# A change to a kernel

A Trainium2 kernel in raw Bass. Each change is traced through the code before it is run; then its result is given, and at the end why.

## The inputs

The reference program's inputs, by name, type and shape:

~~~text
L0_attn_a_x: float32 [16, 256, 128]
L0_attn_a_Wq: float32 [128, 128]
L0_attn_a_bq: float32 [128]
L0_attn_a_Wk: float32 [128, 128]
L0_attn_a_bk: float32 [128]
L0_attn_a_Wv: float32 [128, 128]
L0_attn_a_bv: float32 [128]
L0_attn_b_w_tor: float32 [128, 128]
L0_attn_b_b_tor: float32 [128]
L0_attn_b_in_proj_w: float32 [384, 128]
L0_attn_b_in_proj_b: float32 [384]
L0_attn_b_out_w: float32 [128, 128]
L0_attn_b_out_b: float32 [128]
L0_ffn_Wr: float32 [128, 8]
L0_ffn_Wg: float32 [8, 128, 512]
L0_ffn_Wu: float32 [8, 128, 512]
L0_ffn_Wd: float32 [8, 512, 128]
~~~

## The kernel

This version passes the check below. Parts that the changes do not touch are left out, as marked.

~~~python
from contextlib import ExitStack
import numpy as np
import concourse.bass as bass
from concourse import mybir
F32 = mybir.dt.float32
F32R = mybir.dt.float32r
BF16 = mybir.dt.bfloat16
I32 = mybir.dt.int32
U32 = mybir.dt.uint32
ALU = mybir.AluOpType
ACT = mybir.ActivationFunctionType
X = mybir.AxisListType.X
P = 128
ROWS, POSITIONS, D = 16, 256, 128
TOKENS = ROWS * POSITIONS
TILES = TOKENS // P
HEADS, HD = 16, 8
SCALE = 1.0 / float(np.sqrt(np.float32(HD)))
EPS = 1e-5
BATCH = 4
TB = BATCH * P
QUADS = TILES // BATCH
PAIRS = TILES // 2
EXPERTS, HIDDEN, TOPK = 8, 512, 2
CHUNKS = HIDDEN // P
DEPTH_SCALE = float(1.0 / np.sqrt(12))
REGION = TOKENS + P
STEPS = 71
# ... lines 29 to 36 stand in the diff
    p = np.arange(P)
    c[:, C_IDENT:C_UPPER] = np.eye(P)
    c[:, C_UPPER:C_BIAS] = p[:, None] < p[None, :]
    key = np.arange(32)
    same = (p[:, None] // 16) % 2 == key[None, :] // 16
    turn = (key[None, :] % 16 - p[:, None] % 16) % 16
    near = (turn == 0).astype(np.float32) + (turn == 1) + (turn == 15)
    c[:, C_BIAS:C_EYE] = np.where(same, near, np.float32(-1e30))
    c[:, C_EYE:C_EXPERT] = p[:, None] % 32 == key[None, :]
    c[:, C_EXPERT:C_BASE] = np.arange(EXPERTS)
# ... lines 47 to 55 stand in the diff
        self.sem, self.per = sem, per
    def start(self, eng):
        eng.sem_inc(self.sem, 2 * self.per)
    def wait(self, eng, n, part=None):
        eng.wait_ge(self.sem, n * self.per + (2 * self.per + (self.per if part is None else part)))
    def before(self, eng, n, back):
        eng.wait_ge(self.sem, n * self.per + (3 - back) * self.per)
def settle(k, eng):
    eng.sem_inc(k.idle, 1)
def emptied(eng, sem, n, s, per):
    if s >= 2:
        eng.wait_ge(sem, (n - s % 2) * (per // 2))
# ... lines 68 to 78 left out
def allocate(nc, ctx):
    k = Kernel()
    k.nc = nc
    def sb(name, shape, dt=F32):
        return ctx.enter_context(nc.sbuf_tensor(name, shape, dt))
    k.idle = ctx.enter_context(nc.semaphore("idle"))
    k.used = []
    k.clearing = set()
    def sem(name):
        num = next(n for n in nc.free_semaphores if n not in k.clearing)
        k.used.append(nc.alloc_semaphore(name, num=num))
        return k.used[-1]
    k.sem = sem
    k.wide = [ctx.enter_context(nc.psum_tensor(f"wide{i}", [P, 1024], F32)) for i in range(4)]
    k.bank = [k.wide[i // 2][:, i % 2 * 512:(i % 2 + 1) * 512] for i in range(8)]
    k.stream = sb("stream", [P, TILES, ROW])
    k.const = sb("const", [P, C_END])
    k.ident = k.const[:, C_IDENT:C_UPPER]
    k.upper = sb("upper", [P, P], BF16)
# ... lines 98 to 104 stand in the diff
    k.region = sb("region", [P, EXPERTS], BF16)
    k.wv = [sb("wv_a", [P, D]), sb("wv_b", [P, D])]
    k.wout = sb("wout", [P, D])
    k.wr = sb("wr", [P, EXPERTS])
    k.cols = sb("cols", [P, 4])
    k.rows = sb("rows", [P, D])
# ... lines 111 to 115 left out
def setup(k, d):
    nc = k.nc
    weighed, loaded, staged, folded, bias_there, bias_spread, bias_folded, cleared, evened, summed, parted = (
        k.sem(f"setup_{x}") for x in (
# ... lines 120 to 122 left out
    with ExitStack() as ctx:
        sb = lambda name, shape: ctx.enter_context(nc.sbuf_tensor(f"setup_{name}", shape, F32))
        raw = sb("raw", [P, 6, D])
        cols = sb("cols", [P, 6])
# ... lines 127 to 134 left out
        block = ctx.enter_context(nc.Block(no_gpsimd_drain=True))
# ... lines 136 to 141 left out
        def _(sp):
            for dst, src in first:
                sp.dma_start(dst, src).then_inc(weighed, 16)
            for dst, src in fixed:
                sp.dma_start(dst, src).then_inc(loaded, 16)
            sp.wait_ge(staged, 2)
            for j in range(SPARE):
                sp.dma_start(d.routed[EXPERTS * REGION + j * P:EXPERTS * REGION + (j + 1) * P, :],
                             spare[:, j, :]).then_inc(cleared, 16)
            sp.wait_ge(loaded, 16 * len(fixed))
            sp.wait_ge(cleared, 16 * SPARE)
        @block.tensor
        def _(pe):
            pe.wait_ge(weighed, 16 * len(first))
            nc.tensor.matmul(psF[:, 0:3 * D], raw[:, TORUS, :], raw[:, Q:V + 1, :], start=True, stop=True)
            for j, w in enumerate((Q, K, V)):
                last = nc.tensor.matmul(psB[:, j:j + 1], raw[:, w, :], cols[:, TORUS:TORUS + 1], start=True, stop=True)
            last.then_inc(folded, 1)
            pe.wait_ge(evened, 1)
            nc.tensor.matmul(psE[:, 0:EXPERTS], even[:, :], wr[:, :], start=True, stop=True).then_inc(summed, 1)
            pe.wait_ge(bias_spread, 1)
            nc.tensor.matmul(psB[:, P:2 * P], spread[:, :], k.wout[:, :], start=True, stop=True).then_inc(bias_folded, 1)
        @block.vector
        def _(dve):
# ... lines 166 to 171 left out
                last = nc.vector.memset(empty[:, :, D + 2:ROW], 0.0)
            last.then_inc(staged, 1)
            nc.vector.memset(k.offset[:, :], 0.0)
            dve.wait_ge(weighed, 16 * len(first))
# ... lines 176 to 187 stand in the diff
            nc.vector.tensor_tensor(bias[:, :], psB[:, 2:3], cols[:, V:V + 1], ALU.add).then_inc(bias_there, 1)
            nc.vector.tensor_tensor(k.cols[:, 3:4], psB[:, 1:2], cols[:, K:K + 1], ALU.add).then_inc(bias_there, 1)
# ... lines 190 to 196 stand in the diff
                                  psF[:, 2 * D:3 * D].rearrange("p (i g e) -> p g i e", g=4, e=HD))
            dve.wait_ge(summed, 1)
            nc.vector.tensor_tensor(k.wr[:, :], wr[:, :], psE[:, 0:EXPERTS], ALU.subtract)
            dve.wait_ge(bias_folded, 1)
            nc.vector.tensor_tensor(row[:, :], row[:, :], psB[:, P:2 * P], ALU.add).then_inc(parted, 1)
# ... lines 202 to 214 left out
def crossed(ap, n, tiles):
    return ap.rearrange("(s b m t) c -> m b s (t c)", s=ROWS, b=8, t=tiles)[bass.ds(n, 1)].rearrange("m b s x -> (m b) s x")
def make_table(k, dve, r, ps):
    nc = k.nc
    links = [0]
    def then(ins):
        ins.then_inc(r.table_sem, 1)
        links[0] += 1
        dve.wait_ge(r.table_sem, links[0])
    dve.wait_ge(r.totals, 1)
    then(nc.vector.tensor_copy(r.count_i[:, :], ps[:, 0:EXPERTS]))
    then(nc.vector.tensor_scalar(r.tiles_i[:, :], r.count_i[:, :], P - 1, None, ALU.add))
    then(nc.vector.tensor_scalar(r.tiles_i[:, :], r.tiles_i[:, :], 7, None, ALU.arith_shift_right))
    then(nc.vector.tensor_copy(r.tiles_f[:, :], r.tiles_i[:, :]))
    nc.vector.tensor_scalar(r.jump[:, :], r.tiles_f[:, :], -float(P), float(REGION), ALU.mult, ALU.add)
    then(nc.vector.tensor_tensor_scan(r.upto[:, :], r.tiles_f[:, :], k.tails[:, 0, 0:EXPERTS], 0.0, ALU.add, ALU.add))
    steps = k.const[:, C_STEP:C_ROOT]
    wide = [P, STEPS, EXPERTS]
# ... lines 233 to 238 stand in the diff
    nc.vector.tensor_copy(k.table[:, 0:STEPS, 0], r.row_f[0:1, :])
    nc.vector.memset(r.capped, 0.0)
    then(nc.vector.memset(k.table[:, STEPS:, 0], 0))
    then(nc.vector.tensor_scalar(r.capped[:, BEHIND:BEHIND + STEPS], k.step_expert[0:1, :], float(EXPERTS - 1), None, ALU.min))
    nc.vector.scalar_tensor_tensor(k.table[:, :, 1], r.capped[:, 0:STEPS + BEHIND], float(EXPERTS),
                                   r.capped[:, BEHIND:STEPS + 2 * BEHIND], ALU.mult, ALU.add)
def counted(k, tag, *names):
    return [k.sem(f"{tag}_{x}") for x in names]
def first_layer(k, d):
    nc = k.nc
    tag = "la"
    BLK = 64
# ... lines 251 to 253 left out
    scored, peaked, shifted, flat, risen, mixed, mixed_copied, flipped, inverted, divided, based, summed = counted(
# ... lines 255 to 257 left out
     seen_there, ranked, spotted, placed) = counted(
        k, tag, "stat2", "moments2", "rooted2", "part_rooted2", "normed2", "turned2", "copied2", "logits", "taken", "topped",
        "indexed", "hot", "picked", "seen", "ranked", "spotted", "placed")
    (staged0, staged1, staged2, staged3, weights_high, weights_low, wd_loaded, sent, kept, tails, totals, table_sem, gap, gap_scaled, risen2, cleared,
     o_cleared, weighed) = counted(
# ... lines 263 to 266 left out
    psP, psO, psX = k.bank[4:6], k.bank[6], k.bank[7]
    EARLY = {-4: (0,), -2: (1,), -1: (2, 3), 1: (4, 5), 2: (6, 7)}
    with ExitStack() as ctx:
        sb = lambda name, shape, dt=F32: ctx.enter_context(nc.sbuf_tensor(f"{tag}_{name}", shape, dt))
        two = lambda name, shape, dt=F32: [sb(f"{name}{u}", shape, dt) for u in range(2)]
        each = lambda name, shape: [sb(f"{name}{c}", shape) for c in range(QUADS)]
        stats, mom, root_in, rstd, nmr = (each(x, s) for x, s in (
# ... lines 274 to 276 left out
        norm = sb("norm", [P, BATCH, D])
# ... lines 278 to 284 left out
        side = sb("side", [P, TB])
# ... lines 286 to 290 left out
        hot = two("hot", [P, BATCH, TOPK, EXPERTS])
        both = two("both", [P, BATCH + 1, EXPERTS], BF16)
        spot = sb("spot", [P, BATCH, TOPK, EXPERTS])
        place = sb("place", [P, TILES, TOPK], U32)
        less, rise, total = (two(x, [P, BATCH]) for x in ("less", "rise", "total"))
        stage = [sb(f"stage{u}", [P, HIDDEN]) for u in range(4)]
# ... lines 297 to 302 stand in the diff
        block = ctx.enter_context(nc.Block(no_gpsimd_drain=True))
        @block.sync
        def _(sp):
            def weight(s):
                if s >= 4:
                    sp.wait_ge(weights_low, s - 3)
                sp.dma_start(stage[s % 4][:, :], (d.wg, d.wu)[s % 2][s // 2, :, :]).then_inc(staged[s % 4], 16)
            def keep(c):
                sp.wait_ge(summed, 2 * c + 2)
                sp.dma_start(d.kept[c * TB:(c + 1) * TB, :].rearrange("(t p) c -> p t c", p=P),
                             k.stream[:, c * BATCH:(c + 1) * BATCH, 0:D]).then_inc(kept, 16)
            for s in range(4):
                weight(s)
            for p in range(2 * QUADS + 4):
                c = p // 2
                if 2 * p + 4 < 2 * EXPERTS:
                    weight(2 * p + 4)
                    weight(2 * p + 5)
                if p < EXPERTS:
                    sp.dma_start(k.wd[:, p, :, :], d.wd[p, :, :].rearrange("(j p) c -> p j c", p=P)).then_inc(wd_loaded, 16)
                if p % 2 and 0 <= c - 1 < QUADS:
                    keep(c - 1)
            sp.wait_ge(table_sem, 1)
            for e in range(0, EXPERTS, 2):
                end = sp.value_load(r.count_i[0:1, e:e + 1], min_val=0, max_val=TOKENS)
                sp.dma_start(d.routed[bass.ds(end + e * REGION, P), :], k.tails[:, e, :]).then_inc(tails, 16)
            sp.wait_ge(tails, 16 * EXPERTS)
            sp.wait_ge(kept, 16 * QUADS)
            sp.wait_ge(wd_loaded, 16 * EXPERTS)
        @block.gpsimd
        def _(pool):
            for u in range(2):
                last = nc.gpsimd.memset(stand[u][:, :, :, :, :], 0.0)
            last.then_inc(cleared, 1)
            pool.wait_ge(cleared, 1)
            def root1(c):
                pool.wait_ge(moments, c + 1)
                nc.gpsimd.tensor_scalar(root_in[c][:, 0, :], mom[c][:, :, 1], EPS, None, ALU.add)
                nc.gpsimd.tensor_scalar(root_in[c][:, 1, :], mom[c][:, :, 0], -1.0, None, ALU.mult).then_inc(part_rooted, 1)
# ... lines 342 to 345 left out
                nc.gpsimd.tensor_tensor(nmr[c][:, :], root_in[c][:, 1, :], rstd[c][:, :], ALU.mult).then_inc(rooted, 1)
            def root2(c):
                u = c % 2
                pool.wait_ge(moments2, c + 1)
                rows = k.stream[:, c * BATCH:(c + 1) * BATCH, :]
                nc.gpsimd.tensor_scalar(root_in2[u][:, 0, :], mom2[u][:, :, 1], EPS, None, ALU.add)
                nc.gpsimd.tensor_scalar(root_in2[u][:, 1, :], mom2[u][:, :, 0], -1.0, None, ALU.mult).then_inc(part_rooted2, 1)
# ... lines 353 to 356 left out
                nc.gpsimd.tensor_tensor(rows[:, :, D + 5], root_in2[u][:, 1, :], rows[:, :, D + 4], ALU.mult).then_inc(rooted2, 1)
            def bias_values(c):
                pool.wait_ge(normed, c + 1)
                tile = k.stream[:, c * BATCH:(c + 1) * BATCH, 0:D]
                nc.gpsimd.tensor_tensor(tile, tile, k.rows[:, :].unsqueeze(1).to_broadcast([P, BATCH, D]), ALU.add)\
                    .then_inc(based, 1)
# ... lines 363 to 367 left out
            def dispatch(t):
                if t % BATCH == 0:
                    pool.wait_ge(placed, t // BATCH + 1)
                for j in range(TOPK):
                    pool.indirect_dma_start(d.routed[:, :], bass.IndirectOffsetOnAxis(ap=place[:, t, j:j + 1], axis=0),
                                            k.stream[:, t, :], None).then_inc(sent, 16)
# ... lines 374 to 392 left out
            pool.wait_ge(sent, 16 * TOPK * TILES)
        @block.tensor
        def _(pe):
            pe.wait_ge(o_cleared, 1)
# ... lines 397 to 424 left out
            def turn_x2(c):
                pe.wait_ge(summed, 2 * c + 2)
# ... lines 427 to 543 left out
        def _(dve):
# ... lines 545 to 651 left out
            def weigh(c):
# ... lines 653 to 656 left out
                nc.vector.reciprocal(total[u][:, :], total[u][:, :]).then_inc(weighed, 1)
# ... lines 658 to 689 left out
        def _(act):
# ... lines 691 to 699 left out
            def out_xT(c):
# ... lines 701 to 703 left out
                nc.scalar.activation(xT[c % 2][:, :], psP[0], ACT.Copy).then_inc(copied, 1)
            def out_q(c):
# ... lines 706 to 708 left out
                nc.scalar.activation(qT[:, :], psX, ACT.Identity, bias=k.cols[:, 0:1]).then_inc(q_out, 1)
# ... lines 710 to 727 left out
            def out_x2T(c):
# ... lines 729 to 731 left out
                nc.scalar.activation(x2T[:, :], psP[0], ACT.Copy).then_inc(copied2, 1)
            def rise_up(p, gp, w):
# ... lines 734 to 736 left out
                nc.scalar.activation(probT[p % 2][gp][w][:, :], psP[w], ACT.Exp).then_inc(risen, 1)
            def out_side(p):
# ... lines 739 to 741 left out
                nc.scalar.activation(side[:, :], psO, ACT.Copy).then_inc(mixed_copied, 1)
# ... lines 743 to 748 left out
            act.wait_ge(cleared, 2)
# ... lines 750 to 779 left out
            for e in range(1, EXPERTS, 2):
                end = act.value_load(r.count_i[0:1, e:e + 1], min_val=0, max_val=TOKENS)
                act.dma_start(d.routed[bass.ds(end + e * REGION, P), :], k.tails[:, e, :]).then_inc(tails, 16)
def second_layer(k, d):
    nc = k.nc
    tag = "lb"
    BLK = 32
    (stat, moments, rooted, part_rooted, normed, turned, copied, q_ready, q_out, k_ready, k_out, v_ready, v_out) = counted(
        k, tag, "stat", "moments", "rooted", "part_rooted", "normed", "turned", "copied", "q_ready", "q_out", "k_ready",
        "k_out", "v_ready", "v_out")
# ... lines 790 to 810 stand in the diff
        stats2, mom2, root_in2 = (two(x, s) for x, s in (
            ("stats2", [P, BATCH, 6]), ("mom2", [P, BATCH, 2]), ("root_in2", [P, BATCH])))
        norm = sb("norm", [P, BATCH, D])
        xT, qT = two("xT", [P, TB]), sb("qT", [P, TB])
        x2T = sb("x2T", [P, TB])
        kz = two("kz", [P, 4, TB])
        stand = two("stand", [P, BATCH, 4, 4, 4 * (HD + 1)])
# ... lines 818 to 821 left out
        side = sb("side", [P, TB])
# ... lines 823 to 828 left out
        hot = two("hot", [P, BATCH, TOPK, EXPERTS])
        both = two("both", [P, BATCH + 1, EXPERTS], BF16)
        spot = sb("spot", [P, BATCH, TOPK, EXPERTS])
        place = sb("place", [P, TILES, TOPK], U32)
        less, rise, total = (two(x, [P, BATCH]) for x in ("less", "rise", "total"))
# ... lines 834 to 839 stand in the diff
        block = ctx.enter_context(nc.Block(no_gpsimd_drain=True))
        def probT(c, gp, w):
            if w == 0:
                return (probT00, probT10)[gp]
# ... lines 844 to 862 stand in the diff
            for u in range(2):
                last = nc.gpsimd.memset(stand[u][:, :, :, :, :], 0.0)
            last.then_inc(cleared, 1)
            pool.wait_ge(cleared, 1)
            def root1(c):
# ... lines 868 to 870 left out
                nc.gpsimd.tensor_scalar(root_in[u][:, 1, :], mom[u][:, :, 0], -1.0, None, ALU.mult).then_inc(part_rooted, 1)
# ... lines 872 to 877 left out
                nc.gpsimd.tensor_tensor(nmr[u][:, :], root_in[u][:, 1, :], rstd[u][:, :], ALU.mult).then_inc(rooted, 1)
            def root2(c):
                u = c % 2
                pool.wait_ge(moments2, c + 1)
                nc.gpsimd.tensor_tensor(k.stream[:, c * BATCH:(c + 1) * BATCH, D + 4], root_in2[u][:, :],
                                        k.const[:, C_ROOT:C_TOKEN].to_broadcast([P, BATCH]), ALU.pow).then_inc(rooted2, 1)
            def dispatch(t):
                c = t // BATCH
                if t % BATCH == 0:
                    pool.wait_ge(placed, c + 1)
# ... lines 888 to 892 left out
                for j in range(TOPK):
                    pool.indirect_dma_start(d.routed[:, :], bass.IndirectOffsetOnAxis(ap=place[:, t, j:j + 1], axis=0),
                                            k.stream[:, t, :], None).then_inc(sent, 16)
# ... lines 896 to 907 left out
            pool.wait_ge(sent, 16 * TOPK * TILES)
        @block.tensor
        def _(pe):
# ... lines 911 to 915 left out
            pe.wait_ge(o_cleared, 1)
# ... lines 917 to 945 left out
            def turn_x2(c):
                pe.wait_ge(summed, c + 1)
# ... lines 948 to 995 left out
            def turn(c, gp, w):
# ... lines 997 to 1007 left out
                elif w == 0:
                    if c >= 2:
                        pe.wait_ge(summed, c - 1)
# ... lines 1011 to 1042 left out
            def turn_back(c):
                pe.wait_ge(divided, 2 * c + 2)
                pe.wait_ge(risen, min(4 * (c + 2) + 1, 4 * QUADS))
                if c == QUADS - 1:
                    pe.wait_ge(summed, c)
                for t in range(BATCH):
                    last = nc.tensor.transpose(psP[0][:, t * P:(t + 1) * P], mix[c % 2][:, t, :], k.ident)
                last.then_inc(back, 1)
            def map_out(c):
                pe.wait_ge(back_copied, c + 1)
# ... lines 1053 to 1057 left out
                last.then_inc(mapped, 1)
# ... lines 1059 to 1103 left out
        @block.vector
        def _(dve):
            nc.vector.memset(psO, 0.0).then_inc(o_cleared, 1)
            nc.vector.memset(both[0][:, BATCH, :], 0.0)
            dve.wait_ge(cleared, 1)
            for u in range(2):
# ... lines 1110 to 1128 stand in the diff
                    dve.wait_ge(rooted, c - 1)
                for t in range(BATCH):
                    last = nc.vector.bn_aggr(mom[u][:, t, :], stats[u][:, t, :])
                last.then_inc(moments, 1)
            def measure2(c):
                u = c % 2
                dve.wait_ge(summed, c + 1)
# ... lines 1136 to 1145 left out
                nc.vector.tensor_scalar(root_in2[u][:, :], mom2[u][:, :, 1], EPS, None, ALU.add).then_inc(moments2, 1)
# ... lines 1147 to 1158 left out
            def divide(c, w):
# ... lines 1160 to 1163 left out
                nc.vector.reciprocal(inverse, out[:, :, :, HD]).then_inc(inverted, 1)
                dve.wait_ge(inverted, o + 1)
                if c >= 2:
                    dve.wait_ge(back, c - 1)
                nc.vector.tensor_tensor(mix[c % 2][:, 2 * w:2 * w + 2, :].rearrange("p t (i g e) -> p (t i) g e", g=4, e=HD),
                                        out[:, :, :, 0:HD], inverse.unsqueeze(3).to_broadcast([P, 8, 4, HD]), ALU.mult)\
                    .then_inc(divided, 1)
# ... lines 1171 to 1177 stand in the diff
                    .then_inc(taken, 1)
            def route(c):
                u = c % 2
                dve.wait_ge(taken, c + 1)
# ... lines 1182 to 1190 left out
                nc.vector.tensor_tensor(
                    hot[u][:, :, :, :], index[:, :, 0:TOPK].unsqueeze(3).to_broadcast([P, BATCH, TOPK, EXPERTS]),
                    number.unsqueeze(1).unsqueeze(1).to_broadcast([P, BATCH, TOPK, EXPERTS]), ALU.is_equal).then_inc(hot_there, 1)
# ... lines 1194 to 1197 left out
                nc.vector.tensor_tensor(both[u][:, 0:BATCH, :], hot[u][:, :, 0, :], hot[u][:, :, 1, :], ALU.add).then_inc(picked, 1)
# ... lines 1199 to 1206 left out
            def scale_gap(c):
# ... lines 1208 to 1213 left out
                nc.vector.tensor_tensor(less[u][:, :], less[u][:, :], rstd2, ALU.mult).then_inc(gap_scaled, 1)
            def spot_ranks(c):
# ... lines 1216 to 1218 left out
                nc.vector.tensor_tensor(spot[:, :, :, :], hot[u][:, :, :, :],
                                        rank.unsqueeze(2).to_broadcast([P, BATCH, TOPK, EXPERTS]), ALU.mult).then_inc(spotted, 1)
            def find_places(c):
# ... lines 1222 to 1226 left out
                with nc.allow_low_precision(reason="one term of each sum is not zero, a whole number"):
                    nc.vector.tensor_reduce(place[:, c * BATCH:(c + 1) * BATCH, :], spot[:, :, :, :], X, ALU.add)\
                        .then_inc(placed, 1)
            def weigh(c):
                u = c % 2
                dve.wait_ge(risen2, c + 1)
                nc.vector.tensor_scalar(total[u][:, :], rise[u][:, :], 1.0, None, ALU.add).then_inc(weighed, 1)
                dve.wait_ge(weighed, 3 * c + 1)
                nc.vector.reciprocal(total[u][:, :], total[u][:, :]).then_inc(weighed, 1)
# ... lines 1236 to 1238 left out
            for c in range(-5, QUADS + 4):
# ... lines 1240 to 1256 left out
                    measure1(c + 4)
                if 0 <= c - 2 < QUADS:
                    divide(c - 2, 1)
                if 0 <= c < QUADS:
# ... lines 1261 to 1268 stand in the diff
                    shift(c, 1)
                if 0 <= c - 3 < QUADS:
                    scale_gap(c - 3)
            make_table(k, dve, r, psX)
        @block.scalar
        def _(act):
            nc.scalar.activation(k.warm[:, 4:8], k.warm[:, 0:4], ACT.Exp)
            def normalise1(c):
                u = c % 2
                act.wait_ge(rooted, c + 1)
# ... lines 1279 to 1285 stand in the diff
                act.wait_ge(turned, c + 1)
                if c >= 2:
                    act.wait_ge(v_ready, c - 1)
                nc.scalar.activation(xT[c % 2][:, :], psP[0], ACT.Copy).then_inc(copied, 1)
            def out_q(c):
# ... lines 1291 to 1293 left out
                nc.scalar.activation(qT[:, :], psX, ACT.Identity, bias=k.cols[:, 2:3]).then_inc(q_out, 1)
# ... lines 1295 to 1302 left out
            def out_v(c):
# ... lines 1304 to 1306 left out
                for j in range(4):
                    rows = slice(BLK * j, BLK * (j + 1))
# ... lines 1309 to 1312 left out
            def out_x2T(c):
# ... lines 1314 to 1316 left out
                nc.scalar.activation(x2T[:, :], psP[1], ACT.Copy).then_inc(copied2, 1)
            def out_back(c):
                act.wait_ge(back, c + 1)
                if c >= 1:
                    act.wait_ge(mapped, c)
                nc.scalar.activation(mixT[:, :], psP[0], ACT.Copy).then_inc(back_copied, 1)
            def rise_up(c, gp, w):
# ... lines 1324 to 1328 left out
                nc.scalar.activation(probT(c, gp, w)[:, :], psP[w], ACT.Exp).then_inc(risen, 1)
            def out_side(c, w):
# ... lines 1331 to 1334 left out
                nc.scalar.activation(side[:, :], psO, ACT.Copy).then_inc(mixed_copied, 1)
# ... lines 1336 to 1338 left out
            act.wait_ge(cleared, 2)
# ... lines 1340 to 1366 left out
            act.wait_ge(table_sem, 1)
            for e in range(1, EXPERTS, 2):
                end = act.value_load(r.count_i[0:1, e:e + 1], min_val=0, max_val=TOKENS)
                act.dma_start(d.routed[bass.ds(end + e * REGION, P), :], k.tails[:, e, :]).then_inc(tails, 16)
# ... lines 1371 to 1376 stand in the diff
    loaded = [k.sem(f"moe_{tag}_loaded{u}") for u in range(4)]
    placed, weighed, normed = sem("placed"), sem("weighed"), sem("normed")
    stored = [k.sem(f"moe_{tag}_stored{u}") for u in range(2)]
    psG, psU = k.bank[0:2], k.bank[2:4]
    psH, psX, psY = k.bank[4], k.bank[5:7], k.bank[7]
    FIRST, PASSES = 4, (STEPS - 6) // 4
    with ExitStack() as ctx:
        sb = lambda name, shape, dt=F32: ctx.enter_context(nc.sbuf_tensor(f"moe_{tag}_{name}", shape, dt))
        rows = [sb(f"rows{u}", [P, ROW]) for u in range(4)]
        place = [sb(f"place{u}", [P, 1], U32) for u in range(4)]
        other = [sb(f"other{u}", [P, 1]) for u in range(4)]
# ... lines 1388 to 1394 left out
        block = ctx.enter_context(nc.Block(no_gpsimd_drain=True))
        @block.sync
        def _(sp):
            def step(n, s):
                row = sp.value_load(k.table[0:1, bass.ds(n, 1), 0:1].rearrange("p a c -> p (a c)"), min_val=0, max_val=REGION_ROWS - P)
                if s >= 4:
                    weighed.before(sp, n, 4)
                    settle(k, sp)
                u = s % 4
                sp.dma_start(rows[u][:, :], d.routed[bass.ds(row, P), :]).then_inc(loaded[u], 16)
            loop(sp, step, FIRST, 4, PASSES, STEPS)
        @block.gpsimd
        def _(pool):
# ... lines 1408 to 1416 stand in the diff
        @block.tensor
        def _(pe):
            for x in (turned, gated, upped, crossed, downed):
                x.start(pe)
            def turn(n, s):
# ... lines 1422 to 1424 left out
                nc.tensor.transpose(psX[u][:, 0:P], rows[s % 4][:, 0:D], k.ident).then_inc(turned.sem, 1)
            def experts_of(n):
                both = pe.value_load(k.table[0:1, bass.ds(n, 1), 1:2].rearrange("p a c -> p (a c)"),
                                     min_val=0, max_val=EXPERTS * EXPERTS - 1)
                return both % EXPERTS, both // EXPERTS
            def up(n, s, e):
# ... lines 1431 to 1433 left out
                for j, (ps, done) in enumerate(((psG, gated), (psU, upped))):
                    for i, (x, part) in enumerate(((hi, 0), (hi, 1), (lo, 0))):
                        last = nc.tensor.matmul(ps[u][:, :], x[u][:, :], w(j, part), start=i == 0, stop=i == 2)
                    last.then_inc(done.sem, 1)
            def cross(n, s):
# ... lines 1439 to 1443 left out
                last.then_inc(crossed.sem, 1)
            def down(n, s, e):
# ... lines 1446 to 1452 left out
                last.then_inc(downed.sem, 1)
# ... lines 1454 to 1473 left out
        def _(act):
            nc.scalar.activation(k.warm[:, 4:8], k.warm[:, 0:4], ACT.Silu)
            for x in (high, glowing, crossed_copied, normed):
                x.start(act)
            def normalise(n, s):
                row = rows[s % 4]
                act.wait_ge(loaded[s % 4], (n - s % 4) * 4 + 16)
                nc.scalar.activation(row[:, 0:D], row[:, 0:D], ACT.Identity, bias=row[:, D + 5:D + 6], scale=row[:, D + 4:D + 5])\
                    .then_inc(normed.sem, 1)
            def halve(n, s):
                u = s % 2
                turned.wait(act, n)
                nc.scalar.activation(hi[u][:, :], psX[u][:, 0:P], ACT.Copy).then_inc(high.sem, 1)
            normalise(0, 0)
            normalise(1, 1)
            halve(0, 0)
            halve(1, 1)
            normalise(2, 2)
            def step(n, s):
                if s < STEPS:
                    gated.wait(act, n)
                    nc.scalar.activation(glow[s % 2][:, :], psG[s % 2][:, :], ACT.Silu).then_inc(glowing.sem, 1)
                if s + 2 < STEPS:
                    halve(n + 2, s + 2)
                if s >= 1:
                    m, u = n - 1, (s - 1) % 2
                    crossed.wait(act, m)
                    nc.scalar.activation(hidT[u][:, :], psH[:, :], ACT.Copy).then_inc(crossed_copied.sem, 1)
                if s + 3 < STEPS:
                    normalise(n + 3, s + 3)
            loop(act, step, FIRST, 4, PASSES, STEPS + 1)
        @block.vector
        def _(dve):
            for x in (low, hidden, out_ready, placed, weighed):
                x.start(dve)
            def halve(n, s):
                u = s % 2
                high.wait(dve, n)
                nc.vector.tensor_tensor(lo[u][:, :], psX[u][:, 0:P], hi[u][:, :].bitcast(F32), ALU.subtract).then_inc(low.sem, 1)
            def find_places(n, s):
                v = s % 4
                turned.wait(dve, n)
                if s >= 4:
                    dve.wait_ge(stored[s % 2], (n - s % 2) * 8 - 16)
# ... lines 1518 to 1525 stand in the diff
                nc.vector.tensor_tensor(weight[v][:, :], other[v][:, :], rows[v][:, D + 2:D + 3], ALU.add).then_inc(weighed.sem, 1)
            def give(n, s):
                u = s % 2
                downed.wait(dve, n)
                emptied(dve, stored[u], n, s, 16)
                weighed.wait(dve, n)
                nc.vector.tensor_scalar(out[u][:, :], psY[:, 0:D], weight[s % 4][:, 0:1], None, ALU.mult).then_inc(out_ready.sem, 1)
            halve(0, 0)
            halve(1, 1)
            def step(n, s):
                u = s % 2
                if s < STEPS:
                    find_places(n, s)
                    upped.wait(dve, n)
                    glowing.wait(dve, n)
                    nc.vector.tensor_tensor(hid[u][:, :], psU[u][:, :], glow[u][:, :], ALU.mult).then_inc(hidden.sem, 1)
                    weigh(n, s)
                if s + 2 < STEPS:
                    halve(n + 2, s + 2)
# ... lines 1545 to 1588 stand in the diff
    k.used = []
# ... lines 1590 to 1596 stand in the diff
class Arrays:
    pass
_P = "L0_attn_a_", "L0_attn_b_", "L0_ffn_"
def kernel(**inputs):
# ... lines 1601 to 1623 left out
        arrays[f"in_{name}"] = v
        ap[name] = nc.dram_tensor(f"in_{name}", v.shape, _mybir.dt.from_np(v.dtype), kind="ExternalInput").ap()
    d.x, d.w_split, d.wout, d.wr, d.cols, d.rows = (ap[n] for n in ("x", "w_split", "wout", "wr", "cols", "rows"))
# ... lines 1627 to 1634 stand in the diff
    r = _run(nc, [arrays], core_ids=[0])
    return _np.asarray(r.results[0]["out"]).reshape(ROWS, POSITIONS, D)
~~~

## The check

Each version is built for the chip and then run in the instruction-level simulator with its race detector on. The run must end, and the outputs must be finite and agree with the reference within bounds. A version can fail by a data race, a semaphore race, a deadlock, NaN or inf, wrong values, a read of memory that it has not written, or a refusal by the build. The simulator fills memory that was never written with NaN and refuses most reads of bytes that still belong to an earlier tile.

## Change 1, to the kernel above

~~~diff
--- before.py
+++ after.py
@@ -29,8 +29,8 @@
 BEHIND = 3
 SPARE = STEPS - TOPK * TOKENS // P
 REGION_ROWS = EXPERTS * REGION + SPARE * P
-C_IDENT, C_UPPER, C_BIAS, C_EYE, C_EXPERT, C_BASE, C_STEP, C_ROOT, C_TOKEN, C_TAIL, C_HEAD, C_END = (int(x) for x in np.cumsum(
-    [0, P, P, 32, 32, EXPERTS, EXPERTS, STEPS, 1, TILES, EXPERTS + SPARE, 4]))
+C_IDENT, C_UPPER, C_BIAS, C_EYE, C_EXPERT, C_BASE, C_STEP, C_ROOT, C_TOKEN, C_OUT, C_TAIL, C_HEAD, C_AFTER, C_END = (int(x) for x in np.cumsum(
+    [0, P, P, 32, 32, EXPERTS, EXPERTS, STEPS, 1, TILES, TILES, EXPERTS + SPARE, 4, STEPS]))
 ROW = D + 6
 def constants():
     c = np.zeros((P, C_END), np.float32)
@@ -47,9 +47,11 @@
     c[:, C_BASE:C_STEP] = np.arange(EXPERTS) * REGION
     c[:, C_STEP:C_ROOT] = np.arange(STEPS)
     c[:, C_ROOT] = -0.5
-    c[:, C_TOKEN:C_TAIL] = 2 * (np.arange(TILES) * P + p[:, None])
-    c[:, C_TAIL:C_HEAD] = 2 * (TOKENS + np.arange(EXPERTS + SPARE) * P + p[:, None])
-    c[:, C_HEAD:C_END] = (p[:, None] % 32) // HD == np.arange(4)
+    c[:, C_TOKEN:C_OUT] = np.arange(TILES) * P + p[:, None]
+    c[:, C_OUT:C_TAIL] = p[:, None] % ROWS * POSITIONS + p[:, None] // ROWS * TILES + np.arange(TILES)
+    c[:, C_TAIL:C_HEAD] = TOKENS + np.arange(EXPERTS + SPARE) * P + p[:, None]
+    c[:, C_HEAD:C_AFTER] = (p[:, None] % 32) // HD == np.arange(4)
+    c[:, C_AFTER:C_END] = 16 * ((np.arange(STEPS) + 1) // 2)
     return c
 class Signal:
     def __init__(self, sem, per=1):
@@ -98,7 +100,7 @@
     k.ones = sb("ones", [P, P], BF16)
     k.tails = sb("tails", [P, EXPERTS, ROW])
     k.step_expert = sb("step_expert", [P, STEPS])
-    k.table = sb("table", [1, STEPS + BEHIND, 2], I32)
+    k.table = sb("table", [1, STEPS + BEHIND, 3], I32)
     k.wqk = [sb("wqk_a", [P, 2, D]), sb("wqk_b", [P, 2, D])]
     k.kbias = [sb("kbias_a", [P, 4]), sb("kbias_b", [P, 4])]
     k.eye, k.torus = sb("eye", [P, 32], BF16), sb("torus", [P, 32], BF16)
@@ -176,12 +178,12 @@
             nc.vector.tensor_copy(k.upper[:, :], k.const[:, C_UPPER:C_BIAS])
             nc.vector.tensor_copy(k.torus[:, :], k.const[:, C_BIAS:C_EYE])
             nc.vector.tensor_copy(k.eye[:, :], k.const[:, C_EYE:C_EXPERT])
-            nc.vector.tensor_copy(k.stream[:, :, D], k.const[:, C_TOKEN:C_TAIL])
+            nc.vector.tensor_copy(k.stream[:, :, D], k.const[:, C_TOKEN:C_OUT])
             nc.vector.tensor_copy(k.tails[:, :, D], k.const[:, C_TAIL:C_TAIL + EXPERTS])
             nc.vector.tensor_copy(spare[:, :, D], k.const[:, C_TAIL + EXPERTS:C_HEAD]).then_inc(staged, 1)
             nc.vector.tensor_scalar(k.wqk[0][:, 0, :], raw[:, 0, :], SCALE, None, ALU.mult)
             nc.vector.tensor_copy(k.wqk[0][:, 1, :], raw[:, 1, :])
-            nc.vector.tensor_scalar(k.kbias[0][:, :], k.const[:, C_HEAD:C_END], cols[:, 1:2], None, ALU.mult)
+            nc.vector.tensor_scalar(k.kbias[0][:, :], k.const[:, C_HEAD:C_AFTER], cols[:, 1:2], None, ALU.mult)
             nc.vector.tensor_scalar(k.region[:, :], k.const[:, C_BASE:C_STEP], 1.0 / P, None, ALU.mult)
             nc.vector.tensor_scalar(k.cols[:, 0:1], cols[:, 0:1], SCALE, None, ALU.mult)
             dve.wait_ge(folded, 1)
@@ -190,7 +192,7 @@
             nc.vector.tensor_scalar(k.cols[:, 2:3], psB[:, 0:1], cols[:, Q:Q + 1], SCALE, ALU.add, ALU.mult)
             dve.wait_ge(bias_there, 2)
             nc.vector.tensor_copy(spread[:, :], bias[:, :].to_broadcast([P, P])).then_inc(bias_spread, 1)
-            nc.vector.tensor_scalar(k.kbias[1][:, :], k.const[:, C_HEAD:C_END], k.cols[:, 3:4], None, ALU.mult)
+            nc.vector.tensor_scalar(k.kbias[1][:, :], k.const[:, C_HEAD:C_AFTER], k.cols[:, 3:4], None, ALU.mult)
             nc.vector.tensor_scalar(k.wqk[1][:, 0, :], psF[:, 0:D], SCALE, None, ALU.mult)
             nc.vector.tensor_copy(k.wqk[1][:, 1, :], psF[:, D:2 * D])
             nc.vector.tensor_copy(k.wv[1][:, :].rearrange("p (g i e) -> p g i e", g=4, e=HD),
@@ -233,6 +235,10 @@
     then(nc.vector.tensor_tensor(r.past[:, :, :], steps.unsqueeze(2).to_broadcast(wide),
                                  r.upto[:, :].unsqueeze(1).to_broadcast(wide), ALU.is_ge))
     then(nc.vector.tensor_reduce(k.step_expert[:, :], r.past[:, :, :], X, ALU.add))
+    then(nc.vector.tensor_tensor(r.other, k.step_expert[0:1, 1:STEPS], k.step_expert[0:1, 0:STEPS - 1], ALU.not_equal))
+    then(nc.vector.tensor_tensor(r.other, r.other, k.const[0:1, C_AFTER + 1:C_END], ALU.mult))
+    nc.vector.memset(k.table[:, :, 2], 1)
+    then(nc.vector.tensor_scalar(k.table[:, 1:STEPS, 2], r.other, 1.0, None, ALU.max))
     then(nc.vector.tensor_tensor(r.past[:, :, :], r.past[:, :, :], r.jump[:, :].unsqueeze(1).to_broadcast(wide), ALU.mult))
     then(nc.vector.tensor_reduce(r.row_f[:, :], r.past[:, :, :], X, ALU.add))
     then(nc.vector.scalar_tensor_tensor(r.row_f[:, :], steps, float(P), r.row_f[:, :], ALU.mult, ALU.add))
@@ -297,6 +303,7 @@
         r = Kernel()
         r.totals, r.table_sem = totals, table_sem
         r.row_f, r.capped = side[:, 0:STEPS], side[0:1, TB // 2:TB // 2 + STEPS + 2 * BEHIND]
+        r.other = side[0:1, P:P + STEPS - 1]
         r.count_i, r.tiles_i = sb("count_i", [P, EXPERTS], I32), sb("tiles_i", [P, EXPERTS], I32)
         r.tiles_f, r.upto, r.jump = (sb(x, [P, EXPERTS]) for x in ("tiles_f", "upto", "jump"))
         r.past = prob[0][:, 0, 0:STEPS * EXPERTS].rearrange("p (s e) -> p s e", e=EXPERTS)
@@ -790,21 +797,19 @@
     scored, peaked, shifted, flat, risen, mixed, mixed_copied, flipped, inverted, divided = counted(
         k, tag, "scored", "peaked", "shifted", "flat", "risen", "mixed", "mixed_copied", "flipped",
         "inverted", "divided")
-    back, back_copied, mapped, summed, half_joined, joined, cleared, o_cleared = counted(
-        k, tag, "back", "back_copied", "mapped", "summed", "half_joined", "joined", "cleared", "o_cleared")
+    back, back_copied, mapped, summed, cleared, o_cleared, based = counted(
+        k, tag, "back", "back_copied", "mapped", "summed", "cleared", "o_cleared", "based")
     (stat2, moments2, rooted2, aggregated2, normed2, turned2, copied2, logits, taken, topped, indexed, hot_there, picked,
      seen_there, ranked, spotted, placed, gap, risen2, weighed) = counted(
         k, tag, "stat2", "moments2", "rooted2", "aggregated2", "normed2", "turned2", "copied2", "logits", "taken", "topped",
         "indexed", "hot", "picked", "seen", "ranked", "spotted", "placed", "gap", "risen2", "weighed")
     sent, tails, totals, table_sem, gap_scaled = counted(k, tag, "sent", "tails", "totals", "table", "gap_scaled")
-    kept_loaded = counted(k, tag, *(f"kept{c}" for c in range(QUADS)))
-    outs_loaded = counted(k, tag, "outs0", "outs1")
+    loaded = counted(k, tag, *(f"loaded{c}" for c in range(QUADS)))
     psS = k.wide[0:2]
     psP, psO, psX = k.bank[4:6], k.bank[6], k.bank[7]
     with ExitStack() as ctx:
         sb = lambda name, shape, dt=F32: ctx.enter_context(nc.sbuf_tensor(f"{tag}_{name}", shape, dt))
         two = lambda name, shape, dt=F32: [sb(f"{name}{u}", shape, dt) for u in range(2)]
-        outs = two("outs", [P, BATCH, TOPK * D])
         kept = sb("kept", [P, QUADS, BATCH, D])
         stats, mom, root_in, rstd, nmr = (two(x, s) for x, s in (
             ("stats", [P, BATCH, 6]), ("mom", [P, BATCH, 2]), ("root_in", [P, 2, BATCH]), ("rstd", [P, BATCH]), ("nmr", [P, BATCH])))
@@ -834,6 +839,7 @@
         r = Kernel()
         r.totals, r.table_sem = totals, table_sem
         r.row_f, r.capped = side[:, 0:STEPS], side[0:1, TB // 2:TB // 2 + STEPS + 2 * BEHIND]
+        r.other = side[0:1, P:P + STEPS - 1]
         r.count_i, r.tiles_i = sb("count_i", [P, EXPERTS], I32), sb("tiles_i", [P, EXPERTS], I32)
         r.tiles_f, r.upto, r.jump = (sb(x, [P, EXPERTS]) for x in ("tiles_f", "upto", "jump"))
         r.past = prob[:, 0, 0:STEPS * EXPERTS].rearrange("p (s e) -> p s e", e=EXPERTS)
@@ -844,19 +850,17 @@
             return probT11 if gp else probT01[c % 2]
         @block.sync
         def _(sp):
-            def fetch_outs(c):
-                if c >= 2:
-                    sp.wait_ge(joined, c - 1)
-                sp.dma_start(outs[c % 2][:, :, :].rearrange("p t c -> p (t c)"), crossed(d.outputs, c, BATCH))\
-                    .then_inc(outs_loaded[c % 2], 16)
             for c in range(QUADS):
-                sp.dma_start(kept[:, c, :, :].rearrange("p t c -> p (t c)"), crossed(d.kept, c, BATCH))\
-                    .then_inc(kept_loaded[c], 16)
-                fetch_outs(c)
+                sp.dma_start(kept[:, c, :, :].rearrange("p t c -> p (t c)"), crossed(d.kept, c, BATCH)).then_inc(loaded[c], 16)
+            for c in range(QUADS):
+                sp.wait_ge(summed, c + 1)
+                for t in range(BATCH):
+                    sp.dma_start(crossed(d.out, c, BATCH)[:, :, t * D:(t + 1) * D], k.stream[:, c * BATCH + t, 0:D]).then_inc(based, 16)
             sp.wait_ge(table_sem, 1)
             for e in range(0, EXPERTS, 2):
                 end = sp.value_load(r.count_i[0:1, e:e + 1], min_val=0, max_val=TOKENS)
                 sp.dma_start(d.routed[bass.ds(end + e * REGION, P), :], k.tails[:, e, :]).then_inc(tails, 16)
+            sp.wait_ge(based, 16 * TILES)
             sp.wait_ge(tails, 16 * EXPERTS)
         @block.gpsimd
         def _(pool):
@@ -1110,19 +1114,13 @@
                 for j in range(4):
                     last = nc.vector.memset(stand[u][BLK * j:BLK * (j + 1), :, :, :, j * (HD + 1) + HD], 1.0)
             last.then_inc(cleared, 1)
+            nc.vector.tensor_copy(k.stream[:, :, D], k.const[:, C_OUT:C_TAIL])
             number = k.const[:, C_EXPERT:C_BASE]
-            def join(c):
-                dve.wait_ge(kept_loaded[c], 16)
-                dve.wait_ge(outs_loaded[c % 2], 16 * (c // 2 + 1))
-                tile = k.stream[:, c * BATCH:(c + 1) * BATCH, 0:D]
-                nc.vector.tensor_tensor(tile, kept[:, c, :, :], outs[c % 2][:, :, 0:D], ALU.add).then_inc(half_joined, 1)
-                dve.wait_ge(half_joined, c + 1)
-                nc.vector.tensor_tensor(tile, tile, outs[c % 2][:, :, D:2 * D], ALU.add).then_inc(joined, 1)
             def measure1(c):
                 u = c % 2
-                dve.wait_ge(joined, c + 1)
-                for t in range(BATCH):
-                    last = nc.vector.bn_stats(stats[u][:, t, :], k.stream[:, c * BATCH + t, 0:D])
+                dve.wait_ge(loaded[c], 16)
+                for t in range(BATCH):
+                    last = nc.vector.bn_stats(stats[u][:, t, :], kept[:, c, t, :])
                 last.then_inc(stat, 1)
                 dve.wait_ge(stat, c + 1)
                 if c >= 2:
@@ -1171,7 +1169,7 @@
             def add_map(c):
                 dve.wait_ge(mapped, c + 1)
                 tile = k.stream[:, c * BATCH:(c + 1) * BATCH, 0:D]
-                nc.vector.tensor_tensor(tile, psP[0].rearrange("p (t c) -> p t c", c=D), tile, ALU.add).then_inc(summed, 1)
+                nc.vector.tensor_tensor(tile, psP[0].rearrange("p (t c) -> p t c", c=D), kept[:, c, :, :], ALU.add).then_inc(summed, 1)
             def take(c):
                 dve.wait_ge(logits, c + 1)
                 nc.vector.tensor_copy(logit[:, :, :], psP[1][:, 0:BATCH * EXPERTS].rearrange("p (t e) -> p t e", e=EXPERTS))\
@@ -1261,8 +1259,6 @@
                     peak(c, 1)
                 if 0 <= c - 3 < QUADS:
                     take(c - 3)
-                if 0 <= c + 5 < QUADS:
-                    join(c + 5)
                 if 0 <= c - 3 < QUADS:
                     route(c - 3)
                 if 0 <= c < QUADS:
@@ -1279,7 +1275,7 @@
                 if c >= 1:
                     act.wait_ge(turned, c)
                 for t in range(BATCH):
-                    last = nc.scalar.activation(norm[:, t, :], k.stream[:, c * BATCH + t, 0:D], ACT.Identity,
+                    last = nc.scalar.activation(norm[:, t, :], kept[:, c, t, :], ACT.Identity,
                                                 bias=nmr[u][:, t:t + 1], scale=rstd[u][:, t:t + 1])
                 last.then_inc(normed, 1)
             def out_xT(c):
@@ -1371,6 +1367,7 @@
 def experts(k, d, layer):
     nc = k.nc
     tag = "ab"[layer]
+    total = (d.kept, d.out)[layer]
     sem = lambda name, per=1: Signal(k.sem(f"moe_{tag}_{name}"), per)
     turned, high, low, gated, upped, glowing, hidden = (sem(x) for x in ("turned", "high", "low", "gated", "upped", "glowing", "hidden"))
     crossed, crossed_copied, downed, out_ready = sem("crossed"), sem("crossed_copied"), sem("downed"), sem("out_ready")
@@ -1408,9 +1405,14 @@
             def step(n, s):
                 u = s % 2
                 out_ready.wait(pool, n)
+                if s >= 1:
+                    after = pool.value_load(k.table[0:1, bass.ds(n, 1), 2:3].rearrange("p a c -> p (a c)"),
+                                            min_val=1, max_val=16 * STEPS)
+                    pool.wait_ge(stored[1 - u], after)
                 settle(k, pool)
-                pool.indirect_dma_start(d.expert[:, :], bass.IndirectOffsetOnAxis(ap=place[s % 4][:, 0:1], axis=0),
-                                        out[u][:, :], None, bounds_check=2*TOKENS-1, oob_is_err=False).then_inc(stored[u], 16)
+                pool.indirect_dma_start(total[:, :], bass.IndirectOffsetOnAxis(ap=place[s % 4][:, 0:1], axis=0),
+                                        out[u][:, :], None, bounds_check=TOKENS - 1, oob_is_err=False,
+                                        compute_op=ALU.add).then_inc(stored[u], 16)
             loop(pool, step, FIRST, 4, PASSES, STEPS)
             for u in range(2):
                 pool.wait_ge(stored[u], 16 * ((STEPS + 1 - u) // 2))
@@ -1518,8 +1520,7 @@
                 settle(k, dve)
                 nc.vector.scalar_tensor_tensor(other[v][:, :], rows[v][:, D + 1:D + 2], k.step_expert[:, bass.ds(n, 1)],
                                                rows[v][:, D + 3:D + 4], ALU.not_equal, ALU.mult)
-                nc.vector.scalar_tensor_tensor(place[v][:, :], rows[v][:, D + 1:D + 2], k.step_expert[:, bass.ds(n, 1)],
-                                               rows[v][:, D:D + 1], ALU.not_equal, ALU.add).then_inc(placed.sem, 1)
+                nc.vector.tensor_copy(place[v][:, :], rows[v][:, D:D + 1]).then_inc(placed.sem, 1)
             def weigh(n, s):
                 v = s % 4
                 placed.wait(dve, n)
@@ -1545,44 +1546,6 @@
                 if s >= 2:
                     give(n - 2, s - 2)
             loop(dve, step, FIRST, 4, PASSES, STEPS + 2)
-def combine(k, d):
-    nc = k.nc
-    half_joined, joined = k.sem("join_half"), k.sem("join_joined")
-    loaded = [k.sem(f"join_loaded{n}") for n in range(QUADS)]
-    stored = k.sem("join_stored")
-    with ExitStack() as ctx:
-        outs = [ctx.enter_context(nc.sbuf_tensor(f"join_outs{n}", [P, BATCH, TOPK * D], F32)) for n in range(QUADS)]
-        sums = ctx.enter_context(nc.sbuf_tensor("join_sums", [P, QUADS, BATCH, D], F32))
-        block = ctx.enter_context(nc.Block(no_gpsimd_drain=True))
-        def fetch(eng, n):
-            eng.dma_start(outs[n][:, :, :], d.outputs[n * TB:(n + 1) * TB, :].rearrange("(t p) c -> p t c", p=P))\
-                .then_inc(loaded[n], 16)
-        def give(eng, n):
-            eng.wait_ge(joined, n + 1)
-            eng.dma_start(crossed(d.out, n, BATCH), sums[:, n, :, :].rearrange("p t c -> p (t c)"))\
-                .then_inc(stored, 16)
-        @block.sync
-        def _(sp):
-            for n in range(0, QUADS, 2):
-                fetch(sp, n)
-            for n in range(0, QUADS, 2):
-                give(sp, n)
-            sp.wait_ge(stored, 16 * QUADS)
-        @block.scalar
-        def _(act):
-            for n in range(1, QUADS, 2):
-                fetch(act, n)
-            for n in range(1, QUADS, 2):
-                give(act, n)
-            act.wait_ge(stored, 16 * QUADS)
-        @block.vector
-        def _(dve):
-            for n in range(QUADS):
-                dve.wait_ge(loaded[n], 16)
-                nc.vector.tensor_tensor(sums[:, n, :, :], k.stream[:, n * BATCH:(n + 1) * BATCH, 0:D], outs[n][:, :, 0:D], ALU.add)\
-                    .then_inc(half_joined, 1)
-                dve.wait_ge(half_joined, n + 1)
-                nc.vector.tensor_tensor(sums[:, n, :, :], sums[:, n, :, :], outs[n][:, :, D:2 * D], ALU.add).then_inc(joined, 1)
 def finish(k):
     k.nc.clear_and_free_semaphores(k.used)
     k.clearing = {s.num for s in k.used}
@@ -1590,7 +1553,7 @@
 def build(nc, d):
     with ExitStack() as ctx:
         k = allocate(nc, ctx)
-        stages = [(setup,), (first_layer,), (experts, 0), (second_layer,), (experts, 1), (combine,)]
+        stages = [(setup,), (first_layer,), (experts, 0), (second_layer,), (experts, 1)]
         for stage, *half in stages:
             stage(k, d, *half)
             finish(k)
@@ -1627,8 +1590,6 @@
     d.wv, d.wg, d.wu, d.wd, d.const = ap["wv"], ap["wg"], ap["wu"], ap["wd"], ap["const"]
     scratch = lambda name, shape, dt: nc.dram_tensor(name, shape, dt).ap()
     d.routed = scratch("routed", (REGION_ROWS, ROW), F32)
-    d.expert = scratch("expert_out", (2 * (TOKENS + (EXPERTS + SPARE) * P), D), F32)
-    d.outputs = d.expert[0:2 * TOKENS, :].rearrange("(t j) c -> t (j c)", j=TOPK)
     d.kept = scratch("kept", (TOKENS, D), F32)
     d.out = nc.dram_tensor("out", (TOKENS, D), _mybir.dt.float32, kind="ExternalOutput").ap()
     build(nc, d)
~~~

### Trace

1. Hunks in order.
- Constants: C_OUT and C_AFTER are added. C_TOKEN and C_TAIL lose their factor of 2. `k.table` gets a third column.
- Setup: slices are renamed to the new bounds.
- `make_table`: four instructions on `r.other`, which is `side[0:1, 128:198]`, and on `k.table[:, :, 2]`.
- Second layer: `outs`, `join`, `joined` and `half_joined` go. `loaded[c]` and `based` arrive. `kept` is read directly, SP writes `d.out`, and `stream[:, :, D]` is rewritten.
- Experts: Pool waits on `stored[1 - u]` and scatters with `compute_op=ALU.add` into `d.kept` or `d.out`. `place` becomes a copy.
- `combine`, `d.expert` and `d.outputs` go.

2. Constant table. There are 14 names and 14 widths. SPARE = 71 - 64 = 7, so C_TAIL to C_HEAD holds 15 columns: 8 for tails and 7 for spare, as the setup slices take them. C_ROOT stays one column. The C_AFTER slice from +1 holds 70 values, matching `k.step_expert[0:1, 1:STEPS]` and `r.other` (STEPS - 1 = 70). Shapes agree.

3. Token numbers in layer b. `crossed` splits a token as s*256 + b*32 + m*4 + t, with m = c and partition p = b*16 + s. C_OUT gives (p % 16)*256 + (p // 16)*32 + tile, where tile = 4c + t. For p = 17, tile 5: 256 + 32 + 5 = 293, and `crossed` gives s=1, b=1, m=1, t=1, also 293. In layer a, `keep` stores `(t p)`, so token = tile*128 + p, which is C_TOKEN. Both match the rows that receive the sum.

4. Does the rewrite of `stream[:, :, D]` precede dispatch? It stands on DVE before the loop, and dispatch waits for `placed`, which later DVE instructions increment. Queues on VectorE are FIFO, and several same-engine completion waits lie between. The first layer's readers finished at `pool.wait_ge(sent, ...)`. Ordered.

5. Removed `join`. Its waits were the two load semaphores. `measure1` now has `dve.wait_ge(loaded[c], 16)`, one DMA per semaphore. ACT reads `kept` after `rooted`, which follows `moments`, which follows that wait. `add_map` is on DVE, after the same wait. `kept[:, c]` is written once, so no slot reuse exists. The stream's 0:D columns are first written by `add_map`; printed readers such as `turn_x2` and `measure2` wait for `summed`. No reader of the old joined tile is printed.

6. Base store. SP waits `summed >= c + 1`, then sends four DMAs of [128,128] into `crossed(...)[:, :, t*D:(t+1)*D]`, shape [8,16,128]. Element counts are equal, and the kept load already pairs a [128,512] side with [8,16,512]. SP ends with `based >= 16 * TILES` = 512, the total of 32 DMAs, so even overlapping completions cannot meet it early. No printed line writes stream 0:D after `summed`. Every `d.out` row is therefore written before the experts start. SP also loads all `kept` before its first `summed` wait, so no cycle forms.

7. Accumulate against accumulate. The Trainium skill's DMA page states that an accumulating DMA reads and later writes its row, and that another write in between is lost; duplicate indices inside one DMA also lose addends. Inside one step all real rows belong to one expert, and a token's two choices differ, so each token occurs once. Tail and spare numbers are at least 4096, above `bounds_check=TOKENS - 1` = 4095, and are dropped.

8. Between steps: does a changed expert wait for everything older? For n=1, column 2 is 16*(2//2)=16 on `stored[0]`: step 0. For n=2: 16 on `stored[1]`: step 1. For n=37: 16*19=304 on `stored[0]`: steps 0..36 even, 19 of them. For n=70: 16*35=560 on `stored[1]`: 35 odd steps. Same parity remains: `give` calls `emptied(dve, stored[u], n, s, 16)`, a wait of (n - u)*8. For n=5 that is 32, steps 1 and 3; for n=70 it is 560, 35 even steps 0..68. Pool waits for `out_ready` of n, so n-2 is complete. Only n-1 and n can overlap, and then only when their experts are equal, hence with disjoint tokens.

9. The value 1 for an unchanged expert. `stored[1 - u] >= 1` at n=1 needs step 0's DMA, already issued; it is not used as proof of landing. No two DMAs on one `stored` semaphore are in flight, by step 8, so full counts are unambiguous. The loaded value lies in 1..560, within `min_val=1, max_val=16 * STEPS`. Pool's loop ends at STEPS, so n stays below 71. At the end `16 * ((STEPS + 1 - u) // 2)` waits for 36 and 35 DMAs.

10. `place` reuse. For s>=4 DVE waits (n - u)*8 - 16; at n=4 that is 16, step 0's DMA, the last user of `place[0]`. The copy casts an exact whole float to U32, and the store semaphore guards it. `weight` still chooses through `other`.

11. `make_table`. `row_f` occupies side columns 0..70, `other` 128..197, `capped` 256..332: disjoint. The earlier readers of `side` on PE precede the matmul behind `totals`. `r.other` and `step_expert` are chained by `then`, so reads follow completed writes. One neighbour pair is not chained: `nc.vector.memset(k.table[:, :, 2], 1)` is followed directly by a `tensor_scalar` that writes `k.table[:, 1:STEPS, 2]`. Can the 1 land last? Both are VectorE writes. The skill's VectorE page says the next op does not start until the pipe empties and calls this an output hazard; its warning concerns a read after a write, and no read is in this pair. FIFO order with the flush gives the right final bytes. Whether the detector wants a semaphore there is not shown.

12. Operands. `stored` waits with a register follow the form of `Signal.wait` with a loop value. GpSimd is the engine that accumulate requires, and f32 to f32 has no cast. The large `outs` buffers are gone from layer b; constants grow by 412 bytes and the table by 296 per partition, small growth with no formable total.

13. Weighing. No certain failure was found. The riskiest new access is the accumulate into shared rows, closed by `pool.wait_ge(stored[1 - u], after)` with `emptied`. The remaining possible fault is the unchained write pair in step 11, a data race if the detector counts it. The forecast is a pass.

Verdict before the run: it passes the check (chance of passing: 71 in 100).

### Result

The version failed with a data race.

~~~text
RaceCondition: Single-core race (core 0)
WRITE(table) without proper synchronization with prior op WRITE(table) which is DVE instruction #464, but this WRITE is only synchronized with DVE instructions through #463.
Prior Instruction I-3116 : DVE Memset wait:S[la_table]>=9 out=[dt.int32@table_set+2:[[222, 1], [3, 74]]] mode=Const constant=1 
Current Instruction I-3117 : DVE TensorScalarPtr out=[dt.int32@table_set+5:[[222, 1], [3, 70]]] in=[dt.float32@la_side_set+128:[[512, 1], [1, 70]], 1] op0=AluOpType.max reverse0=False op1=AluOpType.bypass reverse1=False apply_transpose=False is_tensor_scalar_addr=False is_scalar_tensor_tensor=False is_tensor_tensor_scan=False negate_second_output=False  update:S[la_table]++1
~~~

## Trying a fix

Step 11 named this pair: I-3116 is the unchained memset of `k.table[:, :, 2]` (offset 2, step 3, 74 elements), instruction #464; I-3117 is the `tensor_scalar` writing 70 of them from offset 5. Its coverage ends at #463, `la_table` 9. `then` must enclose the memset, in both layers.

~~~diff
--- before.py
+++ after.py
@@ -238,5 +238,5 @@
     then(nc.vector.tensor_tensor(r.other, k.step_expert[0:1, 1:STEPS], k.step_expert[0:1, 0:STEPS - 1], ALU.not_equal))
     then(nc.vector.tensor_tensor(r.other, r.other, k.const[0:1, C_AFTER + 1:C_END], ALU.mult))
-    nc.vector.memset(k.table[:, :, 2], 1)
+    then(nc.vector.memset(k.table[:, :, 2], 1))
     then(nc.vector.tensor_scalar(k.table[:, 1:STEPS, 2], r.other, 1.0, None, ALU.max))
     then(nc.vector.tensor_tensor(r.past[:, :, :], r.past[:, :, :], r.jump[:, :].unsqueeze(1).to_broadcast(wide), ALU.mult))
~~~

The memset becomes link 10 and DVE waits for it before overwriting columns 1 to 70. `links` counts the extra increment itself, and the printed outside waits on `table_sem` ask only for 1, so no count shifts. Later unchained table writes touch other elements. The remaining risk is a fault hidden behind this one, chiefly the accumulating scatters of adjacent steps or the register wait on `stored[1 - u]`; a pass is more likely than not. Chance of passing: 76 in 100.

The patched version failed with a semaphore race.

~~~text
SemaphoreRace: Pool (I-3883) waits for semaphore $179 moe_a_stored0 >= 1, which can be met part-way through Pool (I-3871) (incremented it to 16): on hardware the wait may pass before all of it has landed.
~~~

### A second try, on top of the first

The first fault is gone; a second, which it hid, now shows. The run reaches the experts: Pool's I-3883 waits for `moe_a_stored0` >= 1, and I-3871 raises it to 16. That fits step 1, whose table value is 1 when its expert is unchanged. One DMA's increment of 16 lands in parts, so 1 proves nothing; trace step 9 overlooked this. The 1 comes from `ALU.max` with 1.0. A repair needs whole DMAs: for a change 16*((n+1)//2), otherwise 16 less. The smaller count covers the DMAs up to n-3, and `emptied` already placed n-1 after those. Steps 1 and 2 would give 0 and must take 16, the full count of n-1. Forming the value in `make_table` repairs both parities and both layers; the unchanged-expert overlap remains from step 3.

~~~diff
--- before.py
+++ after.py
@@ -237,7 +237,7 @@
     then(nc.vector.tensor_reduce(k.step_expert[:, :], r.past[:, :, :], X, ALU.add))
     then(nc.vector.tensor_tensor(r.other, k.step_expert[0:1, 1:STEPS], k.step_expert[0:1, 0:STEPS - 1], ALU.not_equal))
-    then(nc.vector.tensor_tensor(r.other, r.other, k.const[0:1, C_AFTER + 1:C_END], ALU.mult))
+    then(nc.vector.scalar_tensor_tensor(r.other, r.other, 16.0, k.const[0:1, C_AFTER + 1:C_END], ALU.mult, ALU.add))
     then(nc.vector.memset(k.table[:, :, 2], 1))
-    then(nc.vector.tensor_scalar(k.table[:, 1:STEPS, 2], r.other, 1.0, None, ALU.max))
+    then(nc.vector.tensor_scalar(k.table[:, 1:STEPS, 2], r.other, -16.0, 16.0, ALU.add, ALU.max))
     then(nc.vector.tensor_tensor(r.past[:, :, :], r.past[:, :, :], r.jump[:, :].unsqueeze(1).to_broadcast(wide), ALU.mult))
     then(nc.vector.tensor_reduce(r.row_f[:, :], r.past[:, :, :], X, ALU.add))
~~~

Every loaded value is now a multiple of 16 from 16 to 560. At n=3 with an unchanged expert it is 16: step 0 is counted, and step 2 was issued only after `emptied` saw that 16. Every count asked for belongs to an issued DMA, so no deadlock arises. Number and order of the instructions stay. What remains is whether overlapping accumulates to disjoint rows are accepted, as the earlier plain scatters were; a pass is likely. Chance of passing: 80 in 100.

The patched version passed the check.

The run confirms both patches together; the patched version was not run on a chip. It cures the faults: the fill is ordered and each loaded count is whole. Given up is overlap at steps 1 and 2. Try 1's "columns 1 to 70" are entries 1 to 70 of column 2. Try 2's "must take 16" is unproven: no run tried 0 or no wait there.

## Why change 1 failed

Two rules decide the case, each from a message. A DVE write to bytes that an earlier DVE instruction wrote has to be synchronized with it; queue order alone does not count. A wait on a DMA's semaphore may not be one that a single DMA's increment meets part-way.

Before the change the table had no third column, and the bare write of `k.table[:, 0:STEPS, 0]` touched other elements than the fill after it. The printed waits on `stored` asked for whole DMAs: `emptied` starts at s = 2 with 16, and `find_places` starts at s = 4 with 16.

On a chip the harm of the write pair is unclear. The Trainium skill's VectorE page says that the flush is no data-visibility fence and that an instruction not held starts earlier; what it measures stale is reads. The partial count stood only where the expert is unchanged, so the rows were disjoint and nothing relied on it as proof of landing.

The trace in hindsight. Step 11 went wrong. It found the exact pair, then closed it with "FIFO order with the flush gives the right final bytes". That took the flush as full ordering, although the VectorE page adds that a next op not held starts earlier; both writes start on the same partition of the same tensor, so the output gives no hold. It also said that whether the detector wants a semaphore "is not shown". The printed function suggests it: `nc.vector.memset(r.capped, 0.0)` is followed by `then(nc.vector.memset(k.table[:, STEPS:, 0], 0))` before the `tensor_scalar` that rewrites part of `r.capped`, so an overlapping bare write is separated there by a chained instruction.

Step 9 looked at the wait for 1 and let it go because it is "not used as proof of landing". That is so, but the check judges the wait itself, and its "full counts are unambiguous" does not reach a count of 1. Step 13 kept only the write pair as a possible fault and forecast a pass.

Step 5 listed only the two load semaphores as the waits of `join`; it also waited on `half_joined`, between its own two adds, and nothing is lost because both adds are gone. The counts in steps 2, 8, 11 and 12 hold on recount.

To carry over. When a VectorE instruction rewrites bytes that an earlier VectorE instruction wrote, check that a completion wait on the earlier write, or on a later compute instruction of that queue, or an explicit drain, stands between the two writes. When a wait on a DMA semaphore takes its count from a table, check every value it can load, the one meant as "no wait" included: no DMA's increment may be able to meet it part-way. A whole number of DMAs is safe where waits ensure that those DMAs have landed before the next one on that semaphore is issued, as `emptied` and `out_ready` do here.
